# A change to a kernel

A Trainium2 kernel in raw Bass. Each change is traced through the code before it is run; then its result is given, and at the end why.

## The inputs

From the reference program:

~~~python
kernel_name = 'mk_conv_preact_d4_conv_nchw384_r2_eb9fee'
~~~

The reference program's inputs, by name, type and shape:

~~~text
x: float32 [2, 192, 64, 64]
L0_conv_w_qkv: float32 [576, 192]
L0_conv_w_dw3: float32 [576, 1, 3, 3]
L0_conv_w_dw5: float32 [576, 1, 5, 5]
L0_conv_w_dw7: float32 [576, 1, 7, 7]
L0_conv_w_pconv: float32 [576, 1728]
L0_conv_w_proj: float32 [192, 192]
L0_conv_temperature: float32 [8, 1, 1]
L0_conv_attn_scales: float32 [3]
L1_conv_w_qkv: float32 [576, 192]
L2_conv_W_proj: float32 [416, 192]
L2_conv_b_proj: float32 [416]
L2_conv_A_log: float32 [192, 16]
L2_conv_D: float32 [192]
L2_conv_dt_bias: float32 [192]
L2_conv_W_out: float32 [192, 192]
L2_conv_b_out: float32 [192]
L3_conv_w: float32 [192, 1, 7, 7]
L3_conv_b: float32 [192]
~~~

## The kernel

This version passes the check below. Parts that the changes do not touch are left out, as marked.

~~~python
import concourse.bass as bass
from concourse import mybir
from contextlib import ExitStack
F32 = mybir.dt.float32
BF16 = mybir.dt.bfloat16
F16 = mybir.dt.float16
ALU = mybir.AluOpType
ACT = mybir.ActivationFunctionType
AX = mybir.AxisListType.X
B, C, H, W = 2, 192, 64, 64
HW = H * W
HC = C // 2
QKV = 3 * C
HD = 24
HH = HC // HD
EPS_GN = 1e-5
BH = 2 * B
NT = 3
KS = [3, 5, 7]
PHASES = 32
BLOCKS = 128
TAPROWS = 56
YS = 3
MD = 3 * PHASES
# ... lines 25 to 28 left out
SHIFTED = [0, 1, 2, 5, 6, 7]
BP = 8
UPB = BP // 2
NBATCH = QKV // (2 * BP)
NK = 14
NBLK = B * PHASES
# ... lines 35 to 38 left out
class Arena:
    def __init__(self, mem, size):
        self.mem, self.size, self.at = mem, size, 0
    def take(self, *dims):
        n = 1
        for d in dims:
            n *= d
        v = self.mem[:, self.at:self.at + n]
        self.at += n
        assert self.at <= self.size, (self.at, self.size)
        if len(dims) == 2:
            v = v.rearrange("p (a b) -> p a b", a=dims[0])
        if len(dims) == 3:
            v = v.rearrange("p (a b c) -> p a b c", a=dims[0], b=dims[1])
        return v
    def take16(self, *dims, dt=BF16):
        n = 1
        for d in dims:
            n *= d
        v = self.mem[:, self.at:self.at + n // 2].bitcast(dt)
        self.at += n // 2
        assert self.at <= self.size
        if len(dims) == 2:
            v = v.rearrange("p (a b) -> p a b", a=dims[0])
        if len(dims) == 3:
            v = v.rearrange("p (a b c) -> p a b c", a=dims[0], b=dims[1])
        return v
# ... lines 66 to 69 left out
def linear(nc, out, wa, wc, o0, t, src, n0, n):
    last = None
    if t < 2:
        lo = 64 * t
        nc.tensor.matmul(out, wa[:, o0:o0 + 128], src[:, t, n0:n0 + n], start=True, stop=False)
        return nc.tensor.matmul(out, wc[lo:lo + 64, o0:o0 + 128], src[lo:lo + 64, 2, n0:n0 + n], start=False, stop=True)
    for b in range(B):
        lo = 64 * b
        nc.tensor.matmul(out[lo:lo + 64], wa[:, o0 + 128:o0 + 192], src[:, b, n0:n0 + n], start=True, stop=False)
    for b in range(B):
        lo = 64 * b
        last = nc.tensor.matmul(out[lo:lo + 64], wc[lo:lo + 64, o0 + 128:o0 + 192], src[lo:lo + 64, 2, n0:n0 + n],
                                start=False, stop=True)
    return last
def build(nc, inp, out):
    with ExitStack() as ctx:
        SIZE = 53100
        mem = ctx.enter_context(nc.sbuf_tensor("mem", [128, SIZE], F32))
        ps = ctx.enter_context(nc.psum_tensor("ps", [128, 8, 512], F32))
        n_sem = [0]
        def sem(name):
            n_sem[0] += 1
            return ctx.enter_context(nc.semaphore(f"{name}_{n_sem[0]}"))
# ... lines 93 to 99 stand in the diff
        sem.norm = ([sem("norm_x_loaded") for _ in range(NT)], sem("norm_consts"), sem("norm_moments"),
                    sem("norm_vector_chain"), sem("norm_averaged"), sem("norm_rooted"), sem("norm_var_ready"),
                    [sem("norm_tile_done") for _ in range(NT)])
        def dram(name, shape):
            return nc.dram_tensor(name, shape, F32).ap()
        base_d = nc.dram_tensor("base_phases", [QKV, TAPROWS, PITCH0], F16).ap()
        d_dram = nc.dram_tensor("depthwise_out", [PHASES, 3 * QKV, 4 * BLOCKS], F16).ap()
        planes_d = nc.dram_tensor("l3_planes", [B, C, TAPROWS, 2 * PLANE], F16).ap()
        conv_d = dram("l3_conv", [B, C, HW])
        x2 = dram("x_after_1", [B, C, HW])
        xin = inp["x"].rearrange("b c h w -> b c (h w)")
        xout = out.rearrange("b c h w -> b c (h w)")
        ar = Arena(mem, SIZE)
        ident = ar.take(128)
        gacc = ar.take(BH, 3 * HC)
        attn_w = ar.take(BH, HC)
        stats = ar.take(NT * 8, 6)
        keep = ar.at
        def fresh():
            a = Arena(mem, SIZE)
# ... lines 120 to 126 stand in the diff
        keep = ar.at
        layer0_attention(nc, sem, fresh(), ps, inp, vall, ident, gacc, attn_w, xin, xt, stats)
        x2_stored = layer1(nc, sem, fresh(), ps, inp, xt, x2, ident, gacc, attn_w, stats)
        layer2(nc, sem, fresh(), ps, inp, xt, x2, x2_stored, ident, stats)
        layer3(nc, sem, fresh(), ps, inp, xt, xout, planes_d, conv_d, stats)
def group_norm(nc, sem, ar, ps, inp, layer, ident, xt, x_dram=None, dst=None, phased=None, apply=True,
               more_sp=None, more_pool=None, ready_stats=None):
    gm = ar.take(2 * 192)
    stats = ar.take(NT * 8, 6)
    mv = ar.take(NT, 2)
    sq = ar.take(NT, 1)
    gst = ar.take(NT, 2)
    var = ar.take(NT)
# ... lines 140 to 145 left out
    before = sem.norm_steps[0]
    steps = (NT * 8 if ready_stats is None else 0) + NT + 1 + 4 + 7
    sem.norm_steps[0] = before + steps
    stats = stats if ready_stats is None else ready_stats
    dst = xt if dst is None else dst
    L = layer
    def by_phase(t, r):
        return (phased[:, t, :].rearrange("p (f r y x) -> p f r y x", f=8, r=4, y=16)[:, :, r],
                xt[:, t, :].rearrange("p (y r x f) -> p f r y x", y=16, r=4, x=8)[:, :, r])
    with nc.Block() as block:
        @block.sync
        def _(sp):
            if x_dram is not None:
                for t in range(NT):
                    for p0, b, c0, n in pieces(t):
                        sp.dma_start(xt[p0:p0 + n, t, :], x_dram[b, c0:c0 + n, :]).then_inc(loaded[t], 16)
            if L == 0:
                sp.dma_start(ident, inp["ident"]).then_inc(consts, 16)
            sp.dma_start(gm, inp["gmat"]).then_inc(consts, 16)
            if more_sp is not None:
                more_sp(sp)
        if more_pool is not None:
            @block.gpsimd
            def _(pool):
                more_pool(pool)
        @block.vector
        def _(dve):
# ... lines 173 to 177 left out
            for t in range(NT):
                if x_dram is not None:
                    dve.wait_ge(loaded[t], 16 * len(pieces(t)))
                for k in range(8 if ready_stats is None else 0):
                    last = nc.vector.bn_stats(stats[:, t * 8 + k, :], xt[:, t, 512 * k:512 * k + 512])
                    last.then_inc(chain, 1)
# ... lines 184 to 192 left out
            nc.vector.tensor_tensor(mv[:, :, 1], mv[:, :, 1], sq[:, :, 0], ALU.add).then_inc(stat_done, 1)
# ... lines 194 to 207 left out
            if phased is not None:
                for t in range(2):
                    for r in range(4):
                        o, x = by_phase(t, r)
                        nc.vector.tensor_scalar(o, x, rs[:, t:t + 1], nb[:, t:t + 1], ALU.mult, ALU.add).then_inc(normed[t], 1)
            elif apply:
                nc.vector.tensor_scalar(dst[:, 0], xt[:, 0], rs[:, 0:1], nb[:, 0:1], ALU.mult, ALU.add).then_inc(normed[0], 1)
                nc.vector.tensor_scalar(dst[:, 1], xt[:, 1], rs[:, 1:2], nb[:, 1:2], ALU.mult, ALU.add).then_inc(normed[1], 1)
        @block.tensor
        def _(pe):
            pe.wait_ge(consts, 16 * (L + 2))
            pe.wait_ge(stat_done, L + 1)
            for t in range(NT):
                last = linear(nc, ps[:, t, 0:2], gm[:, 0:192], gm[:, 192:384], 0, t, mv, 0, 2)
            last.then_inc(averaged, 1)
        @block.scalar
        def _(act):
            act.wait_ge(ready, L + 1)
            nc.scalar.activation(sd, var, ACT.Sqrt).then_inc(rooted, 1)
            act.wait_ge(chain, before + steps)
            if phased is not None:
                for r in range(4):
                    o, x = by_phase(2, r)
                    nc.scalar.activation(o, x, ACT.Identity, bias=nb[:, 2:3], scale=rs[:, 2:3]).then_inc(normed[2], 1)
            elif apply:
                nc.scalar.activation(dst[:, 2], xt[:, 2], ACT.Identity, bias=nb[:, 2:3],
                                     scale=rs[:, 2:3]).then_inc(normed[2], 1)
    return rs, nb
def layer0_depthwise(nc, sem, ar, ps, inp, xin, ident, base_d, d_dram):
    xn = ar.take(NT, HW)
    at = ar.at
    raw = ar.take(NT, HW)
    group_norm(nc, sem, ar, ps, inp, 0, ident, raw, x_dram=xin, phased=xn)
    ar.at = at
    NM, NSTB, NWIN, NSTG = 5, 4, 3, 3
# ... lines 243 to 246 left out
    WB = BP * YS * MD
# ... lines 248 to 250 left out
    pw = xn.rearrange("p t n -> p (t n)")[:, 0:NK * QKV].bitcast(F16).rearrange("p (a k n) -> p a k n", a=2, k=NK)
# ... lines 252 to 294 left out
    def edge_taps(n, q):
        size, pitch = 8 * (q + 1), MD + PHASES - 8 * (q + 1)
        at = MD + 16 * (0, 1, 3)[q]
        src = w32[n % 2].rearrange("p (c s) -> p c s", s=TAPS0)[0:64 + TAPROWS, :, at:at + 2 * size]
# ... lines 299 to 308 left out
    with nc.Block() as block:
        @block.sync
        def _(sp):
# ... lines 312 to 331 left out
            def load_windows(n):
                slot, c0 = n % NWIN, 2 * BP * n
# ... lines 334 to 378 left out
        def _(pe):
            def base(m, g):
# ... lines 381 to 384 left out
                c0, x = 128 * m, slice(512 * g, 512 * g + 512)
# ... lines 386 to 390 left out
            def unit(n, k):
# ... lines 392 to 394 left out
                for pair in (2 * k, 2 * k + 1):
                    for o in (1, 0, 2):
                        lo, hi = 8 * (o == 0), BLOCKS - 8 * (o == 2)
                        for i, (a, xa) in enumerate(((0, 0), (1, 0), (0, 1))):
                            for t in range(2):
# ... lines 400 to 403 left out
                                c0 = a * WB + YS * MD * pair + MD * (0, 2, 1)[o]
# ... lines 405 to 420 left out
        def _(act):
            def base(m, g):
                j = 8 * m + g
                for b in range(B):
# ... lines 425 to 428 left out
                    nc.scalar.copy(stb_part(m, g, 0, b), base_psum(m, g, b).rearrange("p (r n) -> p r n", r=4)).then_inc(base_hi, 1)
            def taps(n):
# ... lines 431 to 435 left out
                src, dst = dense_taps(n)
                nc.scalar.copy(dst[0], src).then_inc(w_hi, 1)
                for q in range(3):
                    src, dst = edge_taps(n, q)
                    nc.scalar.copy(dst[0], src).then_inc(w_hi, 1)
            def unit(n, k):
# ... lines 442 to 445 left out
                nc.scalar.copy(stg_part(n, k, 0), dw_psum(u)).then_inc(dw_hi, 1)
# ... lines 447 to 449 left out
            for n in range(NBATCH):
# ... lines 451 to 456 left out
                if n in (PW_AT + 1, PW_AT + 4):
                    h = (n - PW_AT) // 3
                    act.wait_ge(pw_in, 16 * (h + 1))
                    nc.scalar.copy(pw[:, 0, NK // 2 * h:NK // 2 * (h + 1)], pw32).then_inc(pw_hi, 1)
        @block.gpsimd
        def _(pool):
            def shift(m, g):
                if g in SHIFTED:
# ... lines 465 to 467 left out
                    src, dst = grid(stb[0:width(m), (8 * m + g) % NSTB]), grid(ext[0:width(m), SHIFTED.index(g)])
                    if g >= 5:
                        src, dst = src[:, :, :, 0:7], dst[:, :, :, 1:8]
                    else:
                        src, dst = src[:, :, :, 1:8], dst[:, :, :, 0:7]
                    nc.gpsimd.tensor_copy(dst, src).then_inc(ext_done, 1)
            def split_taps(n):
                pool.wait_ge(w_hi, NTAP * (n + 1))
                src, dst = dense_taps(n)
                nc.gpsimd.tensor_tensor(dst[1], src, dst[0], ALU.subtract).then_inc(w_lo, 1)
                for q in range(3):
                    src, dst = edge_taps(n, q)
                    nc.gpsimd.tensor_tensor(dst[1], src, dst[0], ALU.subtract).then_inc(w_lo, 1)
# ... lines 481 to 491 left out
        def _(dve):
            def base(m, g):
                for b in range(B):
                    dve.wait_ge(base_hi, 2 * (8 * m + g) + b + 1)
                    nc.vector.tensor_tensor(stb_part(m, g, 1, b), base_psum(m, g, b).rearrange("p (r n) -> p r n", r=4),
                                            stb_part(m, g, 0, b), ALU.subtract).then_inc(base_lo, 1)
            def unit(n, k):
                u = UPB * n + k
                dve.wait_ge(dw_hi, u + 1)
                nc.vector.tensor_tensor(stg_part(n, k, 1), dw_psum(u), stg_part(n, k, 0), ALU.subtract).then_inc(dw_lo, 1)
# ... lines 502 to 508 left out
            for n in range(NBATCH):
                for k in range(UPB):
                    for m, g in base_before(n, k):
                        base(m, g)
                    unit(n, k)
                if n in (PW_AT + 2, PW_AT + 5):
                    h = (n - PW_AT) // 3
                    dve.wait_ge(pw_hi, h + 1)
                    half = slice(NK // 2 * h, NK // 2 * (h + 1))
                    nc.vector.tensor_tensor(pw[:, 1, half], pw32, pw[:, 0, half], ALU.subtract).then_inc(pw_lo, 1)
def layer0_pointwise(nc, sem, ar, ps, inp, d_dram, gacc, vall):
    NSLOT = 3
    pw = ar.take16(2, NK, QKV, dt=F16)
    dbuf = ar.take16(NSLOT, NK * 1024, dt=F16)
    dbuf = dbuf.rearrange("p s (k n) -> p s k n", k=NK)
    qkv = ar.take(2, 2 * C)
# ... lines 525 to 547 stand in the diff
                    for h in range(2):
# ... lines 549 to 573 stand in the diff
                    j = i // 4
                    pe.wait_ge(d_loaded[j % NSLOT][i // 2 % 2], 48 * (j // NSLOT + 1))
# ... lines 576 to 581 stand in the diff
                for x in range(2):
                    for h in range(2):
                        c0 = C * x + HC * h
                        ins = nc.tensor.matmul(ps[0:HC, 6, 4 * x + 2 * b + h:4 * x + 2 * b + h + 1], sqsum[:, b, c0:c0 + HC], ones,
                                               start=(b == 0 and x == 0 and h == 0), stop=True, skip_group_check=True)
            ins.then_inc(norm_sum, 1)
        @block.vector
        def _(dve):
            nc.vector.memset(sqsum, 0.0).then_inc(cleared, 1)
            nc.vector.memset(ones, 1.0).then_inc(cleared, 1)
            dve.wait_ge(cleared, 2)
            for i in range(NBLK):
                dve.wait_ge(qkv_out, i + 1)
                if i >= 2:
                    dve.wait_ge(sq_added, i - 1)
# ... lines 597 to 633 stand in the diff
            sp.dma_start(wp[0:HC], inp["wproj0"]).then_inc(wp_loaded, 16)
# ... lines 635 to 704 stand in the diff
    ssq = ar.take(2, BH)
    nrm = ar.take(2, BH)
    rcp = ar.take(2, BH)
    dg = ar.take(BH, HC)
    sc = ar.take(BH, HC)
    bm = ar.take(HH)
    a = ar.take(BH, HD)
    e = ar.take(BH, HD)
    mx = ar.take(BH)
    ones = ar.take(HC)
    temp = ar.take(2)
    scl = ar.take(3)
    tri = ar.take(HD, HD)
    cmp = ar.take(BH * HD, HD)
    eq = ar.take(BH * HD, HD)
    rank = ar.take(BH, HD)
    em = ar.take(BH, HD)
    se = ar.take(BH)
    wsum = ar.take(BH, HD)
    ar.at = at
    (consts, chain, sums, roots, diag_k, bcast, centred, exped) = sem.attention
    P_ = slice(0, HC)
    def bc(v, shape):
        return v.to_broadcast(shape)
    with nc.Block() as block:
        @block.sync
        def _(sp):
            sp.dma_start(bm[P_], inp["head_mask"]).then_inc(consts, 16)
            sp.dma_start(temp[P_], inp["temperature_rows"]).then_inc(consts, 16)
            sp.dma_start(scl[P_], inp["scales_rows"]).then_inc(consts, 16)
            sp.dma_start(tri[P_], inp["tri"]).then_inc(consts, 16)
            if load is not None:
                for t in range(NT):
                    for p0, b, c0, n in pieces(t):
                        sp.dma_start(load[0][p0:p0 + n, t, :], load[1][b, c0:c0 + n, :]).then_inc(load[2], 16)
        @block.tensor
        def _(pe):
            pe.wait_ge(diag_k, layer + 1)
            nc.tensor.matmul(ps[P_, 0, 0:BH * HC], ones[P_, :], dg[P_].rearrange("p a c -> p (a c)"),
                             start=True, stop=True).then_inc(bcast, 1)
        @block.scalar
        def _(act):
            act.wait_ge(sums, layer + 1)
            nc.scalar.activation(nrm[P_], ssq[P_], ACT.Sqrt).then_inc(roots, 1)
            act.wait_ge(centred, layer + 1)
            nc.scalar.activation(e[P_], em[P_], ACT.Exp).then_inc(exped, 1)
        @block.vector
        def _(dve):
# ... lines 753 to 770 left out
            V.tensor_tensor(dg[P_], idb, bc(rcp[P_, 1, :].unsqueeze(2), [HC, BH, HC]), ALU.mult).then_inc(diag_k, 1)
# ... lines 772 to 780 left out
            else:
                step(V.tensor_scalar(a[P_], a[P_], 1.0 / float(HW) ** 0.5, None, ALU.mult))
            step(V.tensor_reduce(mx[P_], a[P_], AX, ALU.max))
            V.tensor_tensor(em[P_], a[P_], bc(mx[P_].unsqueeze(2), [HC, BH, HD]), ALU.subtract).then_inc(centred, 1)
            if layer == 0:
                for b in range(BH):
# ... lines 787 to 791 left out
                    step(V.tensor_tensor(eb, eb, tri[P_], ALU.mult))
                    step(V.tensor_tensor(cb, cb, eb, ALU.add))
                step(V.tensor_reduce(rank[P_], cmp[P_].rearrange("p (b i) j -> p b i j", b=BH), AX, ALU.add))
            dve.wait_ge(exped, layer + 1)
            parts = [HD // 2, HD * 2 // 3, HD * 3 // 4] if layer == 0 else [HD]
            for k, top in enumerate(parts):
                if layer == 0:
                    step(V.tensor_scalar(em[P_], rank[P_], float(top), None, ALU.is_lt))
                    step(V.tensor_tensor(em[P_], em[P_], e[P_], ALU.mult))
                else:
                    step(V.tensor_copy(em[P_], e[P_]))
                step(V.tensor_reduce(se[P_], em[P_], AX, ALU.add))
                step(V.reciprocal(se[P_], se[P_]))
                if layer == 0:
                    step(V.tensor_scalar(se[P_], se[P_], scl[P_, k:k + 1], None, ALU.mult))
                dst = wsum if k == 0 else em
                step(V.tensor_tensor(dst[P_], em[P_], bc(se[P_].unsqueeze(2), [HC, BH, HD]), ALU.mult))
                if k:
                    step(V.tensor_tensor(wsum[P_], wsum[P_], em[P_], ALU.add))
            for b in range(BH):
# ... lines 812 to 837 stand in the diff
            for h in range(4):
                s = slice(1024 * h, 1024 * h + 1024)
                if x_from is not None:
                    if h >= 2:
                        sp.wait_ge(added, q0 + 2 * NT * (h - 1))
# ... lines 843 to 895 stand in the diff
                        act.wait_ge(summed, q0 + NT * k + t + 1)
                        if k:
# ... lines 898 to 931 stand in the diff
    group_norm(nc, sem, ar, ps, inp, 1, ident, xt_, dst=xn, ready_stats=stats)
    ar.at = at
    SRC = [0, 2, 1]
    NB = HW // 128
    xt = ar.take(2, 2 * C)
    xx = ar.take(B * 2, C)
    wqk = ar.take(2, 2 * C)
    tt = ar.take(B * 2, 2 * C)
    wv = ar.take(2, C)
    wload = sem("l1_weights")
    tsum = sem("l1_transposed")
    tout = sem("l1_transposed_out")
# ... lines 944 to 948 left out
    def parts(b):
# ... lines 950 to 952 left out
    with nc.Block() as block:
        @block.sync
        def _(sp):
            sp.dma_start(wqk[:, 0, :], inp["w1qk"][0:128, :]).then_inc(wload, 16)
            sp.dma_start(wqk[0:64, 1, :], inp["w1qk"][128:192, :]).then_inc(wload, 16)
            sp.dma_start(wv[0:HC], inp["w1v"]).then_inc(wload, 16)
# ... lines 959 to 1003 left out
        def _(act):
            for k in range(NB):
                act.wait_ge(tsum, k + 1)
                nc.scalar.copy(xt[:, k % 2, :], ps[:, k % 2, 0:2 * C]).then_inc(tout, 1)
# ... lines 1008 to 1020 left out
    ar.at = at + 2 * 2 * C + B * 2 * C + 2 * 2 * C + B * 2 * 2 * C + 2 * C
    attention(nc, sem, ar, ps, inp, ident, gacc, attn_w, 1)
    awt = ar.take(BH, HC)
    mm = ar.take(3 * C)
# ... lines 1025 to 1029 left out
    m_out = sem("l1_m_out")
    with nc.Block() as block:
        @block.tensor
        def _(pe):
            for bh in range(BH):
                ins = nc.tensor.transpose(ps[0:HC, 0, bh * HC:(bh + 1) * HC], attn_w[0:HC, bh, :], ident[0:HC, 0:HC])
            ins.then_inc(a_sum, 1)
            pe.wait_ge(a_out, 1)
            for b in range(B):
                for h in range(2):
                    nc.tensor.matmul(ps[:, 1 + b, h * HC:(h + 1) * HC], wv[0:HC, h, 0:128], awt[0:HC, 2 * b + h, :],
                                     start=(h == 0), stop=True, skip_group_check=True)
                    ins = nc.tensor.matmul(ps[64 * b:64 * b + 64, 3 + b, h * HC:(h + 1) * HC], wv[0:HC, h, 128:192],
                                           awt[0:HC, 2 * b + h, :], start=(h == 0), stop=True, skip_group_check=True)
            ins.then_inc(m_sum, 1)
        @block.scalar
        def _(act):
            act.wait_ge(a_sum, 1)
            nc.scalar.copy(awt[0:HC], ps[0:HC, 0, 0:BH * HC].rearrange("p (a c) -> p a c", a=BH)).then_inc(a_out, 1)
            act.wait_ge(m_sum, 1)
            nc.scalar.copy(ma, ps[:, 1:3, 0:C])
            for b in range(B):
                nc.scalar.copy(mc[64 * b:64 * b + 64], ps[64 * b:64 * b + 64, 3 + b, 0:C]).then_inc(m_out, 1)
    return product_block(nc, sem, ar, ps, "l1", xn, mm, (0, C), 2 * C, xt_, stats, x_to=x2)
def layer2(nc, sem, ar, ps, inp, xt, x2, x2_stored, ident, stats):
    xn = xt
    NPR = 2 * C + 64
# ... lines 1057 to 1066 left out
    at = ar.at
# ... lines 1068 to 1070 left out
    ar.at = at
    w16 = [ar.take16(2, NPR, dt=F16) for _ in range(2)]
    x16 = [ar.take16(2 * NT, 512, dt=F16).rearrange("p (s t) n -> p s t n", s=2) for _ in range(2)]
    assert ar.at <= ring_at
    ar.at = ring_at
    stage = ar.take(NT * N_STATE * 128)
    parts = stage.bitcast(BF16).rearrange("p (a n) -> p a n", a=3)
# ... lines 1078 to 1081 left out
    ar.at = at
# ... lines 1083 to 1087 left out
        for dst, src in ((wst[:, 0], inp["w2a"]), (wst[:, 1], inp["w2c"]), (woa, inp["wo2a"]), (woc, inp["wo2c"]),
                          (cols[:, 0:15], inp["cols2"]), (na, inp["alog2"]), (bias_s, inp["bcbias2"])):
# ... lines 1090 to 1094 left out
    norm_at.at = at
    group_norm(nc, sem, norm_at, ps, inp, 2, ident, xt, more_sp=load_weights, more_pool=convert_selector, ready_stats=stats)
# ... lines 1097 to 1102 left out
    x_hi = sem("l2_x_high_part")
    x_lo = sem("l2_x_low_part")
    summed = sem("l2_products_in_psum")
# ... lines 1106 to 1127 left out
    with nc.Block() as block:
        @block.sync
        def _(sp):
            for h in range(2):
                s = slice(2 * CH * h, 2 * CH * h + 2 * CH)
                sp.wait_ge(bcv, 5 * 4 * (h + 1))
                for part in range(3):
                    for b in range(B):
                        for x in range(2):
                            sp.dma_start(bc3[32 * part + 16 * b:32 * part + 16 * b + 16, x, s],
                                         parts[64 * b + 16 * x:64 * b + 16 * x + 16, part, s]).then_inc(moved, 16)
            sp.wait_ge(moved, 16 * 24)
        @block.tensor
        def _(pe):
# ... lines 1142 to 1149 left out
            PASSES = ((0, 0), (1, 0), (0, 1))
            pe.wait_ge(w_hi, 1)
            pe.wait_ge(w_lo, 1)
            for k in range(NK2):
                x = x16[k % 2]
                def bank(i):
# ... lines 1156 to 1191 left out
        def _(act):
            def high(k):
                if k >= 2:
                    act.wait_ge(summed, NOUT * (k - 1))
                nc.scalar.copy(x16[k % 2][:, 0], xn[:, :, 512 * k:512 * k + 512]).then_inc(x_hi, 1)
# ... lines 1197 to 1259 left out
    ar.at = ring_at
# ... lines 1261 to 1283 left out
    py = ps[:, 6:8, :]
# ... lines 1285 to 1402 left out
        def _(pool):
            for t in range(NT):
                for j in range(NCH):
                    if j % 2 == 0:
                        pool.wait_ge(dx_done, 2 * t + j // 2 + 1)
                    for n in range(N):
                        m = count(t, j, n)
                        if n + 2 in POOL_STATES:
                            pool.wait_ge(b_copied, pool_count(t, j, n + 2))
                            nc.gpsimd.tensor_tensor(dbx, dbx, dxs[t % 2][:, bass.ds(j * CH, CH)], ALU.mult).then_inc(dbx_pool, 1)
                        pool.wait_ge(carried, m + 3)
                        pool.wait_ge(c_copied, m + 2)
                        nc.gpsimd.tensor_tensor(hh[:, n % 4, :], hh[:, n % 4, :], cs[:, n % 2, :], ALU.mult).then_inc(hc_pool, 1)
# ... lines 1416 to 1471 left out
    ar.at = at
    bo = cols[:, 0:15].rearrange("p (t k) -> p t k", t=NT)[:, :, 4]
    product_block(nc, sem, ar, ps, "l2", y, wo, (0, 0), C, xt, stats, x_from=x2, x_wait=x2_stored, bias=bo)
def layer3(nc, sem, ar, ps, inp, xt, xout, planes_d, conv_d, stats):
# ... lines 1476 to 1483 left out
    at = ar.at
    win = ar.take16(NW, BP, PITCH, dt=F16)
    end = ar.at
    ar.at = at
    w32 = [ar.take(3 * WC) for _ in range(2)]
    ar.at = max(ar.at, end)
    stg = ar.take(2, 4 * 256)
    tmp = ar.take(HW)
    bias = ar.take(NT)
# ... lines 1493 to 1499 left out
    x_hi = sem("l3_high_part")
    x_lo = sem("l3_low_part")
    columns = sem("l3_mirrored_columns")
    shifted = sem("l3_shifted_planes")
    rows_done = sem("l3_mirrored_rows")
    stored = [sem("l3_planes_stored") for _ in range(NT)]
# ... lines 1506 to 1511 left out
    added = sem("l3_added")
# ... lines 1513 to 1519 left out
    def taps_of(n, q, o, t, a):
        c0 = (n * BP + q) * YS * M3 + o * M3
        return wh[64 * t:64 * t + TAPROWS, a, c0:c0 + M3]
    def bank(n):
        return 2 * (n % 4)
    with nc.Block() as block:
        @block.sync
        def _(sp):
# ... lines 1528 to 1542 left out
            for n in range(NB3):
# ... lines 1544 to 1547 left out
                for t in range(2):
                    for b in range(B):
                        c0 = CB * n + BP * t
# ... lines 1551 to 1616 left out
        def _(pool):
            def grid(v):
                return v.rearrange("p c r h (y x) -> p (c r h) y x", x=8)[:, :, 1:17]
            def taps(i):
                pool.wait_ge(tap_hi, i + 1)
                s = slice(3 * WC * i, 3 * WC * (i + 1))
                q = slice(0, 64 + TAPROWS)
                nc.gpsimd.tensor_tensor(wh[q, 1, s], w32[i % 2][q], wh[q, 0, s], ALU.subtract).then_inc(tap_lo, 1)
            for t in range(NT):
                pool.wait_ge(x_lo, 4 * (t + 1))
                pool.wait_ge(x_hi, 4 * (t + 1))
                k = t % 2
                nc.gpsimd.tensor_copy(grid(pl[:, k, 8:11])[:, :, :, 1:8], grid(pl[:, k, 5:8])[:, :, :, 0:7]).then_inc(shifted, 1)
                nc.gpsimd.tensor_copy(grid(pl[:, k, 11:14])[:, :, :, 0:7], grid(pl[:, k, 0:3])[:, :, :, 1:8]).then_inc(shifted, 1)
                taps(t)
            taps(3)
# ... lines 1633 to 1695 left out
    rows = [(0, p, r) for p in range(8) for r in range(4)]
# ... lines 1697 to 1756 left out
~~~

## The check

Each version is built for the chip and then run in the instruction-level simulator with its race detector on. The run must end, and the outputs must be finite and agree with the reference within bounds. A version can fail by a data race, a semaphore race, a deadlock, NaN or inf, wrong values, a read of memory that it has not written, or a refusal by the build. The simulator fills memory that was never written with NaN and refuses most reads of bytes that still belong to an earlier tile.

## Change 1, to the kernel above

~~~diff
--- before.py
+++ after.py
@@ -93,7 +93,7 @@
         sem.norm_steps = [0]
         sem.product = [sem(n) for n in ("product_weights_high_part", "product_weights_low_part", "product_x_high_part",
                                         "product_x_low_part", "product_in_psum", "product_added")]
-        sem.product_uses = [0]
+        sem.product_uses = [0, 0]
         sem.attention = [sem(n) for n in ("attn_consts", "attn_chain", "attn_square_sums", "attn_roots", "attn_k_diagonal",
                                           "attn_k_broadcast", "attn_centred", "attn_exp")]
         sem.attention_steps = [0]
@@ -120,7 +120,7 @@
             a.at = keep
             return a
         layer0_depthwise(nc, sem, fresh(), ps, inp, xin, ident, base_d, d_dram)
-        vall = mem[:, SIZE - NBLK * C:SIZE].rearrange("p (k c) -> p k c", c=C)
+        vall = mem[:, SIZE - NT * HW:SIZE].bitcast(F16).rearrange("p (a t n) -> p a t n", a=2, t=NT)
         layer0_pointwise(nc, sem, fresh(), ps, inp, d_dram, gacc, vall)
         ar = fresh()
         xt = ar.take(NT, HW)
@@ -525,23 +525,29 @@
     sq = ar.take(2, 2 * C)
     sqsum = ar.take(B, 2 * C)
     ones = ar.take(1)
-    assert ar.at <= ar.size - NBLK * C
+    assert ar.at <= ar.size - NT * HW
     NJ = PHASES // 2
-    HALF = QKV // 2
     d_loaded = [[sem("l0_depthwise_loaded") for _ in range(2)] for _ in range(NSLOT)]
     acc_done = sem("l0_pconv_done")
+    v_sum = sem("l0_v_in_psum")
+    v_hi = sem("l0_v_high_part")
+    v_lo = sem("l0_v_low_part")
     qkv_out = sem("l0_qkv_in_sbuf")
     gram_sum = sem("l0_gram_in_psum")
     cleared = sem("l0_square_sums_cleared")
     squared = sem("l0_squares")
     sq_added = sem("l0_squares_added")
     norm_sum = sem("l0_square_sums_in_psum")
+    def v_tiles(j):
+        return ps[:, 2 + j % 2, :].rearrange("p (b f n) -> p b f n", b=B, f=2)
+    def v_rest(j):
+        return ps[:, (4, 7)[j % 2], 0:256].rearrange("p (f n) -> p f n", f=2)
     with nc.Block() as block:
         @block.sync
         def _(sp):
             for j in range(NJ):
                 if j >= NSLOT:
-                    sp.wait_ge(acc_done, 4 * (j - NSLOT + 1))
+                    sp.wait_ge(v_sum, j - NSLOT + 1)
                 for f in range(2):
                     src, dst = d_dram[2 * j + f], dbuf[:, j % NSLOT, :, 512 * f:512 * f + 512]
                     sp.dma_start(dst[:, 0:NK - 1], src[0:128 * (NK - 1)].rearrange("(k p) n -> p k n", p=128)).then_inc(d_loaded[j % NSLOT][f], 16)
@@ -549,25 +555,43 @@
                         sp.dma_start(dst[64 * h:64 * h + 64, NK - 1], src[128 * (NK - 1):3 * QKV]).then_inc(d_loaded[j % NSLOT][f], 16)
         @block.tensor
         def _(pe):
+            PASSES = ((0, 0), (0, 1), (1, 0))
+            def vconv(j):
+                if j >= 2:
+                    pe.wait_ge(v_lo, j - 1)
+                last = NK - 1
+                for k in range(NK):
+                    d = dbuf[:, j % NSLOT, k].rearrange("p (f a b n) -> p a b f n", f=2, a=2, b=B)
+                    for n, (a, wa) in enumerate(PASSES):
+                        first, final = k == 0 and n == 0, k == last and n == 2
+                        for b in range(B):
+                            rows = slice(64 * b, 64 * b + 64) if k == last else slice(0, 128)
+                            nc.tensor.matmul(v_tiles(j)[:, b], pw[rows, wa, k, 2 * C:2 * C + 128], d[rows, a, b],
+                                             start=(first and b == 0), stop=final, skip_group_check=True)
+                        for b in range(B):
+                            rows = slice(64 * b, 64 * b + 64) if k == last else slice(0, 128)
+                            ins = nc.tensor.matmul(v_rest(j)[64 * b:64 * b + 64], pw[rows, wa, k, 2 * C + 128:3 * C], d[rows, a, b],
+                                                   start=first, stop=final, skip_group_check=True)
+                ins.then_inc(v_sum, 1)
             def pconv(i):
                 j, f, b = i // 4, i // 2 % 2, i % 2
                 if i >= 2:
                     pe.wait_ge(qkv_out, i - 1)
+                last = NK - 1
                 for k in range(NK):
-                    for n, (a, wa) in enumerate(((0, 0), (0, 1), (1, 0))):
-                        for h in range(2):
-                            rows = slice(64 * h, 64 * h + 64) if k == NK - 1 else slice(0, 128)
-                            d = dbuf[rows, j % NSLOT, k, 512 * f + 256 * a + 128 * b:512 * f + 256 * a + 128 * b + 128]
-                            ins = nc.tensor.matmul(ps[:, 2 * (i % 2) + h, 0:HALF], d, pw[rows, wa, k, HALF * h:HALF * h + HALF],
-                                                   start=(k == 0 and n == 0), stop=(k == NK - 1 and n == 2))
+                    for n, (a, wa) in enumerate(PASSES):
+                        rows = slice(64 * (n % 2), 64 * (n % 2) + 64) if k == last else slice(0, 128)
+                        d = dbuf[rows, j % NSLOT, k, 512 * f + 256 * a + 128 * b:512 * f + 256 * a + 128 * b + 128]
+                        ins = nc.tensor.matmul(ps[:, i % 2, 0:2 * C], d, pw[rows, wa, k, 0:2 * C], start=(k == 0 and n == 0), stop=(k == last and n == 2))
                 ins.then_inc(acc_done, 1)
             def gram(i):
                 b, f = i % 2, i // 2
                 x = qkv[:, i % 2, :]
                 pe.wait_ge(qkv_out, i + 1)
                 for h in range(2):
-                    ins = nc.tensor.matmul(ps[0:HC, 4 + b, HC * h:HC * h + HC], x[:, h * HC:(h + 1) * HC], x[:, C + h * HC:C + (h + 1) * HC],
-                                           start=(f == 0 and h == 0), stop=(f == PHASES - 1), skip_group_check=True)
+                    c0 = C * b + HC * h
+                    ins = nc.tensor.matmul(ps[0:HC, 5, c0:c0 + HC], x[:, h * HC:(h + 1) * HC], x[:, C + h * HC:C + (h + 1) * HC],
+                                           start=(i == 0 and h == 0), stop=(f == PHASES - 1), skip_group_check=True)
                 ins.then_inc(gram_sum, 1)
             for i in range(NBLK):
                 if i % 2 == 0:
@@ -576,6 +600,8 @@
                 pconv(i)
                 if i:
                     gram(i - 1)
+                if i % 4 == 3:
+                    vconv(i // 4)
             gram(NBLK - 1)
             pe.wait_ge(sq_added, NBLK)
             for b in range(B):
@@ -597,37 +623,39 @@
                 nc.vector.tensor_tensor(sq[:, i % 2], qkv[:, i % 2], qkv[:, i % 2], ALU.mult).then_inc(squared, 1)
                 dve.wait_ge(squared, i + 1)
                 nc.vector.tensor_tensor(sqsum[:, i % 2], sqsum[:, i % 2], sq[:, i % 2], ALU.add).then_inc(sq_added, 1)
+                if i % 4 == 3:
+                    j = i // 4
+                    s = slice(256 * j, 256 * j + 256)
+                    dve.wait_ge(v_hi, j + 1)
+                    nc.vector.tensor_tensor(vall[:, 1, 0:2, s], v_tiles(j).rearrange("p b f n -> p b (f n)"), vall[:, 0, 0:2, s], ALU.subtract)
+                    nc.vector.tensor_tensor(vall[:, 1, 2, s], v_rest(j).rearrange("p f n -> p (f n)"), vall[:, 0, 2, s], ALU.subtract).then_inc(v_lo, 1)
         @block.scalar
         def _(act):
+            def v_high(j):
+                act.wait_ge(v_sum, j + 1)
+                s = slice(256 * j, 256 * j + 256)
+                nc.scalar.copy(vall[:, 0, 0:2, s], v_tiles(j).rearrange("p b f n -> p b (f n)"))
+                nc.scalar.copy(vall[:, 0, 2, s], v_rest(j).rearrange("p f n -> p (f n)")).then_inc(v_hi, 1)
             for i in range(NBLK):
                 act.wait_ge(acc_done, i + 1)
                 if i >= 2:
                     act.wait_ge(gram_sum, i - 1)
                     act.wait_ge(squared, i - 1)
-                bank = 2 * (i % 2)
-                nc.scalar.copy(qkv[:, i % 2, 0:HALF], ps[:, bank, 0:HALF])
-                nc.scalar.copy(qkv[:, i % 2, HALF:2 * C], ps[:, bank + 1, 0:2 * C - HALF])
-                nc.scalar.copy(vall[:, PHASES * (i % 2) + i // 2, :], ps[:, bank + 1, 2 * C - HALF:HALF]).then_inc(qkv_out, 1)
+                nc.scalar.copy(qkv[:, i % 2], ps[:, i % 2, 0:2 * C]).then_inc(qkv_out, 1)
+                if i % 4 == 3:
+                    v_high(i // 4)
             act.wait_ge(gram_sum, NBLK)
             nc.scalar.copy(gacc[0:HC, :, HC:2 * HC].rearrange("p (b h) c -> p b h c", b=B),
-                           ps[0:HC, 4:6, 0:2 * HC].rearrange("p b (h c) -> p b h c", h=2))
+                           ps[0:HC, 5, 0:2 * C].rearrange("p (b h c) -> p b h c", b=B, h=2))
             act.wait_ge(norm_sum, 1)
             nc.scalar.copy(gacc[0:HC, 0, 0:2 * BH], ps[0:HC, 6, 0:2 * BH])
 def layer0_attention(nc, sem, ar, ps, inp, vall, ident, gacc, attn_w, xin, xt, stats):
     x_loaded = sem("l0_x_loaded")
     attention(nc, sem, ar, ps, inp, ident, gacc, attn_w, 0, (xt, xin, x_loaded))
-    m0 = ar.take(BH, C)
     wp = ar.take(2, C)
-    vs = ar.take(4, 512)
-    assert ar.at <= ar.size - NBLK * C
+    mm = ar.take(3 * C)
     wp_loaded = sem("l0_wproj_loaded")
     m_sum = sem("l0_m_in_psum")
-    m_out = sem("l0_m_in_sbuf")
-    v_sum = sem("l0_v_transposed")
-    v_out = sem("l0_v_in_sbuf")
-    o_sum = sem("l0_out_in_psum")
-    o_add = sem("l0_out_added")
-    NG = B * 8
     with nc.Block() as block:
         @block.sync
         def _(sp):
@@ -635,70 +663,21 @@
         @block.tensor
         def _(pe):
             pe.wait_ge(wp_loaded, 16)
-            for bh in range(BH):
-                ins = nc.tensor.matmul(ps[0:HC, bh, 0:C], attn_w[0:HC, bh, :], wp[0:HC, bh % 2, :], start=True, stop=True)
+            for b in range(B):
+                second = attn_w[0:HC, 2 * b + 1]
+                nc.tensor.matmul(ps[0:HC, b, 0:C], attn_w[0:HC, 2 * b, :], wp[0:HC, 0, :], start=True, stop=True)
+                nc.tensor.matmul(ps[HC:128, b, 0:C], second[:, 0:128 - HC], wp[0:HC, 1, :], start=True, stop=True)
+                ins = nc.tensor.matmul(ps[64 * b:64 * b + 64, 2, 0:C], second[:, 128 - HC:HC], wp[0:HC, 1, :], start=True, stop=True)
             ins.then_inc(m_sum, 1)
-            pe.wait_ge(m_out, 1)
-            for i in range(NG + 1):
-                if i < NG:
-                    b, r, q = i // 8, i // 2 % 4, i % 2
-                    if i >= 2:
-                        pe.wait_ge(v_out, i - 1)
-                    for h in range(2):
-                        for f in range(4):
-                            ins = nc.tensor.transpose(ps[0:HC, 2 * (i % 2) + h, 128 * f:128 * f + 128],
-                                                      vall[:, PHASES * b + 8 * r + 4 * q + f, HC * h:HC * h + HC], ident)
-                    ins.then_inc(v_sum, 1)
-                if i >= 1:
-                    k = i - 1
-                    b, bank = k // 8, 4 + 2 * (k % 2)
-                    pe.wait_ge(v_out, k + 1)
-                    if k >= 2:
-                        pe.wait_ge(o_add, 2 * (k - 1))
-                    for out, c0, n in ((ps[:, bank, :], 0, 128), (ps[64 * b:64 * b + 64, bank + 1, :], 128, 64)):
-                        for h in range(2):
-                            ins = nc.tensor.matmul(out, m0[0:HC, 2 * b + h, c0:c0 + n], vs[0:HC, 2 * (k % 2) + h, :],
-                                                   start=(h == 0), stop=(h == 1))
-                    ins.then_inc(o_sum, 1)
         @block.scalar
         def _(act):
             act.wait_ge(m_sum, 1)
-            nc.scalar.copy(m0[0:HC], ps[0:HC, 0:BH, 0:C]).then_inc(m_out, 1)
-            for i in range(NG):
-                act.wait_ge(v_sum, i + 1)
-                if i >= 2:
-                    act.wait_ge(o_sum, i - 1)
-                for h in range(2):
-                    k = 2 * (i % 2) + h
-                    ins = nc.scalar.copy(vs[0:HC, k, :].rearrange("p (n f) -> p f n", f=4),
-                                         ps[0:HC, k, :].rearrange("p (f n) -> p f n", f=4))
-                ins.then_inc(v_out, 1)
-        @block.vector
-        def _(dve):
-            def part_of(v, i):
-                r, q = i // 2 % 4, i % 2
-                return v.rearrange("p (y r x f) -> p y r x f", y=16, r=4, x=8)[:, :, r, :, 4 * q:4 * q + 4]
-            def moments(i):
-                b, k = i // 8, i % 8
-                lo = 64 * b
-                dve.wait_ge(o_add, 2 * (i + 1))
-                nc.vector.bn_stats(stats[:, 8 * b + k, :], part_of(xt[:, b, :], i))
-                nc.vector.bn_stats(stats[lo:lo + 64, 16 + k, :], part_of(xt[lo:lo + 64, 2, :], i))
-            dve.wait_ge(x_loaded, 16 * 4)
-            for i in range(NG):
-                b, r, q, bank = i // 8, i // 2 % 4, i % 2, 4 + 2 * (i % 2)
-                lo = 64 * b
-                def part(v):
-                    return part_of(v, i)
-                def summed(v):
-                    return v.rearrange("p (y x f) -> p y x f", y=16, x=8)
-                dve.wait_ge(o_sum, i + 1)
-                nc.vector.tensor_tensor(part(xt[:, b, :]), summed(ps[:, bank, :]), part(xt[:, b, :]), ALU.add).then_inc(o_add, 1)
-                nc.vector.tensor_tensor(part(xt[lo:lo + 64, 2, :]), summed(ps[lo:lo + 64, bank + 1, :]),
-                                        part(xt[lo:lo + 64, 2, :]), ALU.add).then_inc(o_add, 1)
-                if i:
-                    moments(i - 1)
-            moments(NG - 1)
+            nc.scalar.copy(mm.rearrange("p (b c) -> p b c", b=3), ps[:, 0:3, 0:C])
+    def block_of(t, k):
+        return xt[:, t, :].rearrange("p (y r x f) -> p y r x f", y=16, r=4, x=8)[:, :, k // 2, :, 4 * (k % 2):4 * (k % 2) + 4]
+    product_block(nc, sem, ar, ps, "l0", None, mm, (0, C), 2 * C, xt, stats, x_wait=(x_loaded, 64),
+                  parts=(vall[:, 0], vall[:, 1]), scale=1.0, block_of=block_of)
+    assert ar.at <= ar.size - NT * HW
 def attention(nc, sem, ar, ps, inp, ident, gacc, attn_w, layer, load=None):
     at = ar.at
     tmp = ar.take(BH, HC)
@@ -812,26 +791,33 @@
                 step(V.tensor_tensor(attn_w[P_, b, :].rearrange("p (h j) -> p h j", h=HH),
                                      bc(wsum[P_, b, :].unsqueeze(1), [HC, HH, HD]),
                                      bc(bm[P_].unsqueeze(2), [HC, HH, HD]), ALU.mult))
-def product_block(nc, sem, ar, ps, tag, src, w, ia, ic, xt, stats, x_from=None, x_to=None, x_wait=None, bias=None):
-    SCALE = 64.0
+def product_block(nc, sem, ar, ps, tag, src, w, ia, ic, xt, stats, x_from=None, x_to=None, x_wait=None, bias=None,
+                  parts=None, scale=64.0, block_of=None):
+    SCALE = scale
     NK = HW // 512
     w16 = [ar.take16(w.free_size(), dt=F16) for _ in range(2)]
-    x16 = [ar.take16(2 * NT, 512, dt=F16).rearrange("p (s t) n -> p s t n", s=2) for _ in range(2)]
+    if parts is None:
+        x16 = [ar.take16(2 * NT, 512, dt=F16).rearrange("p (s t) n -> p s t n", s=2) for _ in range(2)]
     if x_from is not None:
         xr = ar.take(2 * NT, 1024).rearrange("p (s t) n -> p s t n", s=2)
         biased = ar.take(NT, 512)
     (w_hi, w_lo, x_hi, x_lo, summed, added) = sem.product
-    use = sem.product_uses[0]
+    use, splits = sem.product_uses
     sem.product_uses[0] = use + 1
-    k0, q0 = NK * use, NT * NK * use
+    sem.product_uses[1] = splits + (parts is None)
+    k0, q0 = NK * splits, NT * NK * use
     if x_from is not None:
         bias_in = sem(f"{tag}_bias_added")
         loaded = [sem(f"{tag}_residual_loaded") for _ in range(2)]
-    else:
+    elif x_to is not None:
         stored = sem(f"{tag}_stored")
+    def operand(xa, t, k):
+        return x16[k % 2][:, xa, t] if parts is None else parts[xa][:, t, 512 * k:512 * k + 512]
+    def block(t, k):
+        return xt[:, t, 512 * k:512 * k + 512] if block_of is None else block_of(t, k)
     out_free, out0 = (added, q0) if x_from is None else (bias_in, 0)
-    with nc.Block() as block:
-        @block.sync
+    with nc.Block() as program:
+        @program.sync
         def _(sp):
             if x_from is not None:
                 sp.wait_ge(x_wait[0], x_wait[1])
@@ -843,53 +829,55 @@
                     for t in range(NT):
                         for p0, b, c0, n in pieces(t):
                             sp.dma_start(xr[p0:p0 + n, h % 2, t], x_from[b, c0:c0 + n, s]).then_inc(loaded[h % 2], 16)
-                else:
+                elif x_to is not None:
                     sp.wait_ge(added, q0 + 2 * NT * (h + 1))
                     for t in range(NT):
                         for p0, b, c0, n in pieces(t):
                             sp.dma_start(x_to[b, c0:c0 + n, s], xt[p0:p0 + n, t, s]).then_inc(stored, 16)
-        @block.tensor
+        @program.tensor
         def _(pe):
             PASSES = ((0, 0), (1, 0), (0, 1))
             pe.wait_ge(w_hi, use + 1)
             pe.wait_ge(w_lo, use + 1)
             for k in range(NK):
-                x = x16[k % 2]
                 def bank(t):
                     q = NT * k + t
                     if q >= 8:
                         pe.wait_ge(out_free, out0 + q - 7)
                     return ps[:, q % 8, :]
-                pe.wait_ge(x_hi, k0 + k + 1)
-                pe.wait_ge(x_lo, k0 + k + 1)
+                if parts is None:
+                    pe.wait_ge(x_hi, k0 + k + 1)
+                    pe.wait_ge(x_lo, k0 + k + 1)
                 out = [bank(0), bank(1)]
                 for t in range(2):
                     for n, (a, xa) in enumerate(PASSES):
-                        nc.tensor.matmul(out[t], w16[a][:, ia[t]:ia[t] + 128], x[:, xa, t], start=(n == 0), stop=False)
+                        nc.tensor.matmul(out[t], w16[a][:, ia[t]:ia[t] + 128], operand(xa, t, k), start=(n == 0), stop=False)
                 for n, (a, xa) in enumerate(PASSES):
                     for t in range(2):
                         p = slice(64 * t, 64 * t + 64)
-                        ins = nc.tensor.matmul(out[t], w16[a][p, ic:ic + 128], x[p, xa, 2], start=False, stop=(n == 2))
+                        ins = nc.tensor.matmul(out[t], w16[a][p, ic:ic + 128], operand(xa, 2, k)[p], start=False, stop=(n == 2))
                         if n == 2:
                             ins.then_inc(summed, 1)
                 out = bank(2)
                 for n, (a, xa) in enumerate(PASSES):
                     for b in range(B):
-                        nc.tensor.matmul(out[64 * b:64 * b + 64], w16[a][:, ia[b] + 128:ia[b] + C], x[:, xa, b], start=(n == 0), stop=False)
+                        nc.tensor.matmul(out[64 * b:64 * b + 64], w16[a][:, ia[b] + 128:ia[b] + C], operand(xa, b, k), start=(n == 0), stop=False)
                 for n, (a, xa) in enumerate(PASSES):
                     for b in range(B):
                         p = slice(64 * b, 64 * b + 64)
-                        ins = nc.tensor.matmul(out[p], w16[a][p, ic + 128:ic + C], x[p, xa, 2], start=False, stop=(n == 2))
+                        ins = nc.tensor.matmul(out[p], w16[a][p, ic + 128:ic + C], operand(xa, 2, k)[p], start=False, stop=(n == 2))
                 ins.then_inc(summed, 1)
-        @block.scalar
+        @program.scalar
         def _(act):
             def high(k):
                 if k >= 2:
                     act.wait_ge(summed, q0 + NT * (k - 1))
                 nc.scalar.copy(x16[k % 2][:, 0], src[:, :, 512 * k:512 * k + 512]).then_inc(x_hi, 1)
-            high(0)
+            if parts is None:
+                high(0)
             nc.scalar.activation(w16[0], w, ACT.Copy, scale=SCALE).then_inc(w_hi, 1)
-            high(1)
+            if parts is None:
+                high(1)
             for k in range(NK):
                 if x_from is not None:
                     for t in range(NT):
@@ -898,34 +886,39 @@
                             act.wait_ge(added, q0 + NT * (k - 1) + t + 1)
                         nc.scalar.activation(biased[:, t], ps[:, (NT * k + t) % 8, :], ACT.Identity, bias=bias[:, t:t + 1], scale=1.0 / SCALE
                                              ).then_inc(bias_in, 1)
-                if k + 2 < NK:
+                if parts is None and k + 2 < NK:
                     high(k + 2)
-        @block.gpsimd
+        @program.gpsimd
         def _(pool):
-            for k in range(NK):
+            for k in range(NK if parts is None else 0):
                 pool.wait_ge(x_hi, k0 + k + 1)
                 nc.gpsimd.tensor_tensor(x16[k % 2][:, 1], src[:, :, 512 * k:512 * k + 512], x16[k % 2][:, 0], ALU.subtract).then_inc(x_lo, 1)
-        @block.vector
+        @program.vector
         def _(dve):
             V = nc.vector
             dve.wait_ge(w_hi, use + 1)
             V.scalar_tensor_tensor(out=w16[1], in0=w, scalar=SCALE, in1=w16[0], op0=ALU.mult, op1=ALU.subtract).then_inc(w_lo, 1)
+            if x_from is None and x_wait is not None:
+                dve.wait_ge(*x_wait)
             for k in range(NK):
-                s, h = slice(512 * k, 512 * k + 512), k // 2
+                h = k // 2
                 for t in range(NT):
-                    o = xt[:, t, s]
+                    o = block(t, k)
                     if x_from is None:
                         dve.wait_ge(summed, q0 + NT * k + t + 1)
-                        V.scalar_tensor_tensor(out=o, in0=ps[:, (NT * k + t) % 8, :], scalar=1.0 / SCALE, in1=o, op0=ALU.mult, op1=ALU.add
-                                               ).then_inc(added, 1)
+                        p = ps[:, (NT * k + t) % 8, :]
+                        if block_of is None:
+                            V.scalar_tensor_tensor(out=o, in0=p, scalar=1.0 / SCALE, in1=o, op0=ALU.mult, op1=ALU.add).then_inc(added, 1)
+                        else:
+                            V.tensor_tensor(o, p.rearrange("p (f y x) -> p y x f", y=16, x=8), o, ALU.add).then_inc(added, 1)
                     else:
                         dve.wait_ge(bias_in, NT * k + t + 1)
                         dve.wait_ge(loaded[h % 2], 64 * (h // 2 + 1))
                         V.tensor_tensor(o, biased[:, t], xr[:, h % 2, t, 512 * (k % 2):512 * (k % 2) + 512], ALU.add).then_inc(added, 1)
                 for t in range(NT):
                     dve.wait_ge(added, q0 + NT * k + t + 1)
-                    V.bn_stats(stats[:, 8 * t + k, :], xt[:, t, s])
-    return (stored, 16 * 16) if x_from is None else None
+                    V.bn_stats(stats[:, 8 * t + k, :], block(t, k))
+    return (stored, 16 * 16) if x_to is not None else None
 def layer1(nc, sem, ar, ps, inp, xt_, x2, ident, gacc, attn_w, stats):
     xn = ar.take(NT, HW)
     at = ar.at
~~~

### Trace

1. Hunks in order.
 - `sem.product_uses` gets a second counter.
 - `vall` becomes an F16 view `[128, a=2, t=3, 4096]` at the top of `mem`.
 - `layer0_pointwise`: new semaphores `v_sum`, `v_hi`, `v_lo`; `v_tiles` in banks 2 and 3, `v_rest` in banks 4 and 7; the slot-release wait moves from `acc_done` to `v_sum`.
 - PE: new `vconv`; `pconv` shrinks to one bank, `i % 2`; `gram` moves into bank 5.
 - DVE and ACT: new high and low V parts; `qkv` is copied in one piece.
 - `layer0_attention`: the transposes and the output loop go; `mm` is built in banks 0 to 2 and passed to `product_block`.
 - `product_block`: `parts`, `scale`, `block_of`, and `program` as the Block's name.

2. Space of `vall`. `NT * HW` = 12288 words, and `NBLK * C` = 64 * 192 = 12288 words, so the region is the same. As F16 it has 24576 elements = 2 * 3 * 4096. This closes.

3. `dbuf` slots. `sp.wait_ge(v_sum, j - NSLOT + 1)`: for j = 3 it needs `v_sum` 1, from the last matmul of `vconv(0)`. PE runs `pconv(0..3)` before `vconv(0)`, and the Trainium skill (TensorE) states that MATMULs start and complete in program order. All readers of slot 0 are done. For j = 15 the wait is 13, met by `vconv(12)`, same slot 0. It closes.

4. Does the new wait cycle deadlock? At i = 3 PE does `pconv(3)` (needs `qkv_out` 2), `gram(2)` (needs 3), `vconv(0)` (no wait). ACT at i = 3 copies `qkv`, then waits for `v_sum` 1. DVE at i = 3 waits for `qkv_out` 4, then `v_hi` 1. At i = 11 `vconv(2)` waits for `v_lo` 1, produced around i = 3. At i = 63 `vconv(15)` waits for `v_lo` 14, from i = 55. `gram(63)` then needs `qkv_out` 64, which ACT sends before `v_high(15)`. No cycle.

5. V banks across engines. `vconv(j)` reuses banks of j - 2 after `v_lo` j - 1; that increment is on DVE's second subtraction, which waits for `v_hi`, which ACT raises after both its copies. DVE and ACT are therefore ordered on banks 2, 3, 4, 7. `pconv` has banks 0 and 1, `gram` bank 5, the norms bank 6. No overlap between engines.

6. `has_written` bits. `start=(first and b == 0)` clears bank 2 or 3 once; b = 1 finds clear bits and overwrites its 256 columns, then accumulates. `v_rest` starts once per half, on quadrants 0-1 and 2-3 separately. `gram` starts at `i == 0 and h == 0` only; b = 1 (i = 1) writes columns 192 to 383 over clear bits. All three follow the skill's PSUM idiom.

7. Does TensorE conflict with itself in the last chunk? There K is 64. The text is `rows = slice(64 * (n % 2), 64 * (n % 2) + 64) if k == last else slice(0, 128)`. At k = 13, n = 0 uses rows 0-63, n = 1 rows 64-127, n = 2 rows 0-63. All three write `ps[:, i % 2, 0:2 * C]`: one bank, all four quadrants, the same 384 columns. No wait sits between them.

8. The operands' start partitions pick the row tile, so n = 0 and n = 1 are in different row groups, (0) and (64). The Trainium skill (TensorE) says that matmuls in distinct row groups run concurrently, about 4 ns apart. Its PSUM page says that different row tiles cannot access one PSUM bank at the same time, that the ISA does not prevent this, and that two writes from different row tiles of one tiling mode into one bank × quadrant raise the collision error. In-order completion does not keep their streams apart. Nothing in the code does either.

9. The removed code differs here. In the last chunk it had `for h in range(2)` with rows `64 * h` and output `ps[:, 2 * (i % 2) + h, ...]`: row tile 0 went to one bank and row tile 64 to the other, so there each bank always saw the same row tile. `product_block` does likewise: `p = slice(64 * t, ...)` with `out[t]`. `linear` puts `lo` rows into `out[lo:lo + 64]`, different quadrants of one bank. The new `pconv` keeps none of these separations.

10. `vconv` at k = 13: the first b loop writes `v_tiles(j)[:, 0]` from rows 0-63 and `v_tiles(j)[:, 1]` from rows 64-127. These are disjoint columns, but one bank (2 for j = 0) and all quadrants. The collision rule goes by bank × quadrant, not by address, so this is a second instance. The `v_rest` pair writes partitions 0-63 and 64-127, different quadrants, and is clear.

11. `mm`. `ps[HC:128, b, 0:C]` starts at partition 96 with 32 columns of `second`, K = 96 from row 0; `ps[0:HC, b]` covers quadrants 0-2; bank 2 takes 64 rows per batch. `ps[:, 0:3, 0:C]` is thus fully written before the ACT copy after `m_sum`. With `ia = (0, C)` and `ic = 2C` the product reads it correctly.

12. Layout of V. `vall` column 256 j + 128 f + n is phase 2j + f. Block k of 512 holds phases 4k to 4k + 3; `block_of` takes r = k // 2 and the four x-phases from 4 * (k % 2), the same mapping as the removed `part_of`. The PSUM view `(f y x)` is 4 * 16 * 8 = 512. Values agree.

13. Counters. Layer 0 has use 0, splits 0 and leaves `[1, 0]`; layer 1 then has q0 = 24, k0 = 0, matching `x_hi`, `x_lo`, which layer 0 did not raise. `w_hi` needs 2 in layer 1. `stored` is made only with `x_to`, and the return uses the same test. DVE waits `x_loaded` 64 = 4 pieces * 16 before the residual add. These close.

14. Weighing. Ordering between engines, space, layout and counts close. The open fault is PE against PE in steps 7 to 10, met first in `pconv(0)` at its last chunk, on every schedule since the instructions are adjacent. Values in a simulator that runs matmuls one by one would be right, so the failure rests on the race detector treating row tiles of one bank as unordered; that is the remaining doubt. The forecast is a PSUM bank conflict between matmuls of different row tiles.

Verdict before the run: it fails with a data race (chance of passing: 27 in 100).

### Result

The version failed with a data race.

~~~text
PsumBankConflict: PSUM bank conflict (core 0): PE WRITE(ps) and the earlier PE WRITE(ps) both use PSUM bank 0, partitions 0-31, and nothing orders them: the earlier instruction is PE instruction #5392 and engine PE is only synchronized with PE instructions through #5352. PSUM collision: two Tensor Engine matmuls from different row tiles (stationary operands at SBUF partitions 0 and 64, tiling mode 64x128) write the same PSUM bank quadrant (partitions 0-127 and 0-127) without ordering. The PE array runs different row tiles of one tiling mode concurrently; on trn2 this is NRT error 1004 (PSUM_COLLISION) at 4 or more fp32 columns per matmul and silently wrong sums at 1-2 columns.
Prior Instruction I-8062 :  PE Matmult out=[dt.float32@ps_set:[[4096, 128], [1, 384]]] in=[dt.float16@mem_set+11104:[[106200, 64], [1, 384]], dt.float16@mem_set+33056:[[106200, 64], [1, 128]]] start_tensor_calc=False stop_tensor_calc=False tile_size=(64, 128) tile_position=(0, 0) 
Current Instruction I-8063 :  PE Matmult out=[dt.float32@ps_set:[[4096, 128], [1, 384]]] in=[dt.float16@mem_set+6815968:[[106200, 64], [1, 384]], dt.float16@mem_set+6829856:[[106200, 64], [1, 128]]] start_tensor_calc=False stop_tensor_calc=False tile_size=(64, 128) tile_position=(64, 0) 
~~~

## Trying a fix

Steps 7 to 10 found it: #5392 is the second last-chunk pass of `pconv`, at `tile_position=(64, 0)`, against I-8062 at `(0, 0)`, both writing 384 columns of bank 0. Each accumulated bank needs one row tile; step 10's `v_tiles` pair needs the same cure.

~~~diff
--- before.py
+++ after.py
@@ -566,5 +566,5 @@
                         first, final = k == 0 and n == 0, k == last and n == 2
                         for b in range(B):
-                            rows = slice(64 * b, 64 * b + 64) if k == last else slice(0, 128)
+                            rows = slice(0, 64) if k == last else slice(0, 128)
                             nc.tensor.matmul(v_tiles(j)[:, b], pw[rows, wa, k, 2 * C:2 * C + 128], d[rows, a, b],
                                              start=(first and b == 0), stop=final, skip_group_check=True)
@@ -581,5 +581,5 @@
                 for k in range(NK):
                     for n, (a, wa) in enumerate(PASSES):
-                        rows = slice(64 * (n % 2), 64 * (n % 2) + 64) if k == last else slice(0, 128)
+                        rows = slice(0, 64) if k == last else slice(0, 128)
                         d = dbuf[rows, j % NSLOT, k, 512 * f + 256 * a + 128 * b:512 * f + 256 * a + 128 * b + 128]
                         ins = nc.tensor.matmul(ps[:, i % 2, 0:2 * C], d, pw[rows, wa, k, 0:2 * C], start=(k == 0 and n == 0), stop=(k == last and n == 2))
~~~

Both last chunks now use only rows 0 to 63 for a bank written over all partitions, so queue order suffices. The two loads of `src[128 * (NK - 1):3 * QKV]` put the same 64 rows in both halves of `dbuf`; `pw` likely holds its rows twice too, though its loads are left out. `v_rest` keeps its separate quadrants. No count or space changes. What remains is a hidden later fault, such as accuracy at `scale=1.0`. Chance of passing: 88 in 100.

The patched version passed the check.

The pass confirms that one row tile per bank × quadrant cures the fault; the patched version was not run on a chip. "#5392 is the second last-chunk pass" is false: the message gives #5392 to the earlier one, I-8062. "Each accumulated bank needs one row tile" is too wide: `v_rest` keeps two, in different quadrants. Alternating row groups are given up. The forecast guessed at `pw`'s loads. The `v_tiles` hunk was not tested alone.

## Why change 1 failed

The rule comes from the message and the Trainium skill's PSUM page: different row tiles may not write one bank × quadrant at once. In-order completion does not help. The removed code was protected by writing bank `2 * (i % 2) + h` for rows `64 * h`.

A chip would be harmed too: the skill measured error 1004 at 4 or more fp32 columns, and these write 384.

The trace in hindsight. The forecast was right. Steps 7 and 8 decided it and hold. Step 13's "4 pieces * 16" rests on `pieces`, whose body is left out; the removed wait `16 * 4` supports it. The result settles step 14's doubt whether the race detector treats row tiles of one bank as unordered. Step 10's second instance was not reached, since the check stopped earlier; the patched version removes it together with the first, so no run shows it alone. The patch does not touch the code of steps 11 to 13, and the pass of the patched version in the simulator agrees with these steps.

To carry over. When a change places matmuls of fewer than 128 rows in different row groups, list for each matmul the row tile and the PSUM bank and quadrants it writes. Two row tiles of one tiling mode with no ordering between them need different banks or different quadrants, even where their columns are disjoint.
